# A change to a kernel

A Trainium2 kernel in raw Bass. Each change is traced through the code before it is run; then its result is given, and at the end why.

## The inputs

From the reference program:

~~~python
kernel_name = 'mk_conv_preact_d2_conv_nhwc256_r2_291665'
_drawn_inputs = setup_inputs
def setup_inputs(seed: int=0):
    np.random.seed(seed)
    _w = jnp.asarray
    def _rec_inputs():
        import jax
        import jax.numpy as jnp
        _gk = jax.random.key(seed)
        x = 7.22e-05 + 1 * jax.random.normal(jax.random.fold_in(_gk, 1), (32, 32, 32, 128), jnp.float32)
        return x
    x = _rec_inputs()
    def _L0_conv_setup():
        import jax, jax.numpy as jnp
        import numpy as np
        B, V, H, CIN, S = (32, 32, 32, 128, 128)
        key = jax.random.key(seed)
        k1, k2 = jax.random.split(key)
        x = jax.random.normal(k1, (B, V, H, CIN), dtype=jnp.float32)
        accumulators = jax.random.uniform(k2, (V, H, CIN, S), dtype=jnp.float32, minval=0.1, maxval=1.1)
        return {'x': x, 'accumulators': accumulators}
    _L0_conv_all = _L0_conv_setup()
    _L0_conv_in = {k: v for k, v in _L0_conv_all.items() if k in ('accumulators',)}
    del _L0_conv_all
    def _L1_conv_setup():
        import jax, jax.numpy as jnp
        import numpy as np
        NEG_SLOPE = 0.01
        LN_EPS = 1e-05
        L2_EPS = 1e-12
        key = jax.random.key(seed)
        ks = jax.random.split(key, 8)
        B, T, N, C = (16, 32, 32, 128)
        local_feat = jax.random.normal(ks[0], (B, T, N, C), dtype=jnp.float32)
        global_feat = jax.random.normal(ks[1], (B, C), dtype=jnp.float32)
        pos = jax.random.normal(ks[2], (B, T * N, 3), dtype=jnp.float32)
        adj_w = jax.random.normal(ks[3], (C, C), dtype=jnp.float32) * (1.0 / np.sqrt(C))
        affine_w = jax.random.normal(ks[4], (C, C), dtype=jnp.float32) * np.sqrt(2.0 / C)
        affine_b = jnp.zeros((C,), dtype=jnp.float32)
        ln_g = jnp.ones((C,), dtype=jnp.float32)
        ln_b = jnp.zeros((C,), dtype=jnp.float32)
        return {'local_feat': local_feat, 'global_feat': global_feat, 'pos': pos, 'adj_w': adj_w, 'affine_w': affine_w, 'affine_b': affine_b, 'ln_g': ln_g, 'ln_b': ln_b}
    _L1_conv_all = _L1_conv_setup()
    _L1_conv_in = {k: v for k, v in _L1_conv_all.items() if k in ('global_feat', 'pos', 'adj_w', 'affine_w', 'affine_b', 'ln_g', 'ln_b')}
    del _L1_conv_all
    return {'x': x, 'L0_conv_accumulators': _L0_conv_in['accumulators'], 'L1_conv_global_feat': _L1_conv_in['global_feat'], 'L1_conv_pos': _L1_conv_in['pos'], 'L1_conv_adj_w': _L1_conv_in['adj_w'], 'L1_conv_affine_w': _L1_conv_in['affine_w'], 'L1_conv_affine_b': _L1_conv_in['affine_b'], 'L1_conv_ln_g': _L1_conv_in['ln_g'], 'L1_conv_ln_b': _L1_conv_in['ln_b']}
def setup_inputs(seed=0):
    import zlib
    import numpy as np
    out = dict(_drawn_inputs(seed))
    spreads = {'L1_conv_affine_b': (0.0, 0.1), 'L1_conv_ln_g': (1.0, 0.2), 'L1_conv_ln_b': (0.0, 0.1)}
    factors = {}
    for name, (base, spread) in spreads.items():
        noise = np.random.default_rng([zlib.crc32(name.encode()), seed]).standard_normal(out[name].shape)
        drawn = base * np.exp(spread * noise) if base else spread * noise
        out[name] = jnp.asarray(drawn.astype(out[name].dtype))
    for name, factor in factors.items():
        out[name] = (out[name] * factor).astype(out[name].dtype)
    return out
~~~

## The kernel

This version passes the check below. Parts that the changes do not touch are left out, as marked.

~~~python
from contextlib import ExitStack
import concourse.bass as bass
import numpy as np
from concourse import mybir
F32 = mybir.dt.float32
F32R = mybir.dt.float32r
I32 = mybir.dt.int32
ALU = mybir.AluOpType
ACT = mybir.ActivationFunctionType
AX = mybir.AxisListType
P = 128
B = 32
NPOS = 1024
C = 128
G = 32
GC = C // G
Q = P // B
J = NPOS // Q
GN_EPS, LN_EPS, NORM_MIN, SLOPE, SHARP = 1e-5, 1e-5, 1e-12, 0.01, 5.0
CJ = 4
CW = CJ * C
NCH = J // CJ
WS = 4
ZS = 4
AHEAD = 3
U0 = 8
SP0 = 4
SP1 = NCH // U0
GPC = G // U0
TT = NPOS // P
HT = TT // 2
HW = HT * C
UN = 2 * TT
SB = 4
PB = 3
SLOT = [k % PB for k in range(UN - 1)] + [1]
SINCE = [next(d for d in range(1, UN) if SLOT[k - d] == SLOT[k]) for k in range(UN)]
LAG = 3
LIMIT = 64.0
def build(nc, x, acc, adj_w, aff_w, aff_b, ln_g, ln_b, stat_dram, out):
    ctx = ExitStack()
    with ctx:
        def sem(name):
            return ctx.enter_context(nc.semaphore(name))
        def sb(name, shape, dt=F32, c=ctx):
            return c.enter_context(nc.sbuf_tensor(name, shape, dt))
        X = sb("X", [P, J, C])
# ... lines 48 to 52 left out
        Whi = sb("Whi", [P, C], F32R)
        Wlo = sb("Wlo", [P, C], F32R)
        half_p = sb("half_p", [P, TT])
        half_n = sb("half_n", [P, G])
        MR = sb("MR", [P, 2, G])
        flag = sb("flag", [1, 1], I32)
        l0 = ExitStack()
        Wt = sb("Wt", [P, WS, Q, CJ, C], c=l0)
        Z = sb("Z", [P, ZS, CJ, C], c=l0)
        E = sb("E", [P, 2, CJ, C], c=l0)
        ET = sb("ET", [P, 2, CJ, C], c=l0)
        LP = sb("LP", [P, 2, CJ, C], c=l0)
        LS = sb("LS", [P, 2, CJ, C], c=l0)
        nmx = sb("nmx", [P, ZS, CJ], c=l0)
        st = sb("st", [P, SP1, G, 6], c=l0)
        dev = sb("dev", [P, G, SP1, 2], c=l0)
        gsum = sb("gsum", [P, G], c=l0)
        gvar = sb("gvar", [P, G], c=l0)
        col = sb("col", [P, 1], c=l0)
        mcol = sb("mcol", [P, 2], c=l0)
        ones = sb("ones", [P, B], c=l0)
        same_image = sb("same_image", [P, P], c=l0)
# ... lines 75 to 78 left out
        tok = sb("tok", [P, TT, C], c=l1)
# ... lines 80 to 82 left out
        uTh = sb("uTh", [P, 3, HW], F32R, l1)
# ... lines 84 to 89 left out
        hf = sb("hf", [P, HT, C], c=l1)
        OT = sb("OT", [P, HW], c=l1)
        Y = sb("Y", [P, 2, HT, C], c=l1)
        YQ = OT[:, :].rearrange("p (t c) -> p t c", c=C)
        mrb = sb("mrb", [P, 2, G], c=l1)
        n2 = sb("n2", [P, TT], c=l1)
        nrm = sb("nrm", [P, 2, TT], c=l1)
        junk = sb("junk", [P, 2, C], c=l1)
        rn = sb("rn", [P, TT], c=l1)
# ... lines 99 to 106 left out
        PS = ctx.enter_context(nc.psum_tensor("PS", [P, 8, 512], F32))
        TP = [PS[:, i, :] for i in (0, 1)]
        PP = [PS[:, i, :] for i in (2, 3)]
        SS = [PS[:, i, :] for i in (4, 5)]
        MISC = PS[:, 6, :]
        SL = [PS[:, i, :] for i in range(SB)]
        OO = [PS[:, i, :] for i in (4, 5)]
        WB = [PS[:, i, :] for i in (6, 7)]
# ... lines 115 to 118 left out
        s_ac = sem("s_ac")
# ... lines 120 to 125 left out
        s_st = sem("s_st")
        s_gs = sem("s_gs")
        s_gp = sem("s_gp")
        s_zc = sem("s_zc")
        s_z = sem("s_z")
        s_min = sem("s_min")
# ... lines 132 to 135 left out
        s_ln = sem("s_ln")
        s_lw = sem("s_lw")
        s_x1 = sem("s_x1")
        s_stout = sem("s_stout")
        s_mrb = sem("s_mrb")
        s_tok = sem("s_tok")
        s_free = sem("s_free")
        s_res = sem("s_res")
        s_out = [sem(f"s_out{i}") for i in (0, 1)]
        s_cent = sem("s_cent")
        s_gn = sem("s_gn")
# ... lines 147 to 149 left out
        s_rn = sem("s_rn")
        s_unit = sem("s_unit")
        s_T = sem("s_T")
# ... lines 153 to 157 left out
        s_uTl = sem("s_uTl")
# ... lines 159 to 185 left out
        g_tr = sem("g_tr")
        g_cp = sem("g_cp")
        g_av = sem("g_av")
        NST = 8
        NV = 5
        NCONST = 5 + 1 + 2 * Q - 1
        block = ctx.enter_context(nc.Block())
        out_v = out.rearrange("b (p t) c -> b p t c", t=TT)
        @block.sync
        def _(sp):
# ... lines 196 to 210 left out
            with sp.Fori(1, NCH // WS) as r:
                for slot in range(WS):
                    load_weights(r * WS + slot, slot, r * WS + slot - WS + 1, True)
            def gather(b):
                for q in range(Q):
                    r = q * B + b
                    sp.dma_start(tok[q * B:(q + 1) * B, :, :],
                                 X[r:r + 1, :, :].rearrange("o (p t) c -> o p (t c)", t=TT)).then_inc(s_tok, 16)
            def gather_stats(b):
                if b:
                    sp.wait_ge(s_gn, b)
                sp.dma_start(mrb[:, :, :], stat_dram[b:b + 1, :, :].broadcast_to([P, 2, G])).then_inc(s_mrb, 16)
            def gather_residual(b, e):
                if 2 * b + e:
                    sp.wait_ge(s_y4, 2 * b + e)
                for q in range(Q):
                    r = q * B + b
                    sp.dma_start(res[q * B:(q + 1) * B, :, :],
                                 X[r:r + 1, :, :].rearrange("o (p e t) c -> o p e (t c)", e=2, t=HT)[:, :, e, :])\
                        .then_inc(s_res, 16)
            def store(b, e):
                sp.wait_ge(s_y4, 2 * b + e + 1)
                sp.dma_start(out_v[b, :, e * HT:(e + 1) * HT, :], Y[:, e, :, :]).then_inc(s_out[e], 16)
            sp.wait_ge(s_x1, NCH)
            gather(0)
            gather_residual(0, 0)
            sp.wait_ge(s_gp, 2)
            sp.dma_start(stat_dram, MR[0:B, :, :]).then_inc(s_stout, 16)
            sp.wait_ge(s_stout, 16)
            gather_stats(0)
            sp.wait_ge(s_flag, 1)
            bounded = sp.value_load(flag[0:1, 0:1], min_val=0, max_val=1)
            with sp.If(bounded == 1):
                gather_stats(1)
                sp.wait_ge(s_T, 2)
                gather(1)
                for b in range(B):
                    if b + 2 < B:
                        gather_stats(b + 2)
# ... lines 250 to 257 left out
                gather_residual(B - 1, 1)
                store(B - 1, 1)
            with sp.Else():
                for b in range(B):
                    store(b, 0)
                    gather_residual(b, 1)
                    store(b, 1)
# ... lines 265 to 272 left out
        def _(pool):
# ... lines 274 to 281 left out
                n += 1
            assert n == NCONST
            def inverse_deviation(turn):
                pool.wait_ge(s_st, NST * (turn + 1))
                pool.tensor_tensor(MR[:, 1, :], gvar[:, :], half_n[:, :], ALU.pow).then_inc(s_gp, 1)
            def normalise(c, u, first):
                xc = X[:, bass.ds(c * CJ, CJ), :].rearrange("p j (g k) -> p j g k", k=GC)
                z = Z[:, u % ZS, :, :].rearrange("p j (g k) -> p j g k", k=GC)
                if not first:
                    pool.wait_ge(s_e, c - ZS + 1)
                pool.tensor_tensor(z, MR[:, 0, :].unsqueeze(1).unsqueeze(3).broadcast_to([P, CJ, G, GC]), xc,
                                   ALU.subtract).then_inc(s_zc, 1)
                pool.wait_ge(s_zc, c + 1)
                pool.tensor_tensor(z, z, MR[:, 1, :].unsqueeze(1).unsqueeze(3).broadcast_to([P, CJ, G, GC]),
                                   ALU.mult).then_inc(s_z, 1)
            inverse_deviation(0)
            pool.wait_ge(s_gp, 1)
            for c in range(ZS):
                normalise(c, c, True)
            with pool.Fori(1, NCH // ZS) as i:
                for u in range(ZS):
                    normalise(i * ZS + u, u, False)
            inverse_deviation(1)
            tok_g = tok[:, :, :].rearrange("p t (g k) -> p t g k", k=GC)
            def centre(b):
                t = tok_g
                pool.wait_ge(s_mrb, b * 16 + 16)
                pool.wait_ge(s_tok, b * (16 * Q) + 16 * Q)
                pool.tensor_tensor(t, t, mrb[:, 0, :].unsqueeze(1).unsqueeze(3).broadcast_to([P, TT, G, GC]),
                                   ALU.subtract).then_inc(s_cent, 1)
            def group_norm(b):
                t = tok_g
                pool.wait_ge(s_cent, b + 1)
                pool.tensor_tensor(t, t, mrb[:, 1, :].unsqueeze(1).unsqueeze(3).broadcast_to([P, TT, G, GC]),
                                   ALU.mult).then_inc(s_gn, 1)
            def root(b, s):
                pool.wait_ge(s_sqr, (b + 1) * TT)
                pool.tensor_tensor(nrm[:, s, :], n2[:, :], half_p[:, :], ALU.pow).then_inc(s_root, 1)
            def unit(b):
                pool.wait_ge(s_rn, b + 1)
                pool.tensor_tensor(tok[:, :, :], tok[:, :, :], rn[:, :].unsqueeze(2).broadcast_to([P, TT, C]),
                                   ALU.mult).then_inc(s_unit, 1)
            def squares(b, e):
                pool.wait_ge(s_last, b * 2 + (e + 1))
# ... lines 326 to 335 left out
                pool.wait_ge(s_res, (b * 2 + (e + 1)) * (16 * Q))
                pool.tensor_tensor(Y[:, e, :, :], Y[:, e, :, :], res[:, :, :], ALU.add).then_inc(s_y4, 1)
            def image(b, s, first=False, second=False, last=False, late=False):
                if not last:
                    unit(b + 1)
                if not (first or second):
                    add_residual(b - 2, 1)
                if not first:
                    squares(b - 1, 0)
                    inverse_sd(b - 1, 0)
                    add_beta(b - 1, 0)
                    add_residual(b - 1, 0)
                    squares(b - 1, 1)
                if not (last or late):
                    centre(b + 2)
                if not first:
                    inverse_sd(b - 1, 1)
                if not (last or late):
                    group_norm(b + 2)
                if not first:
                    add_beta(b - 1, 1)
                if not (last or late):
                    pool.wait_ge(s_h, b * 2 + 2)
                    root(b + 2, s)
            def attention():
                centre(0)
                group_norm(0)
                root(0, 0)
                unit(0)
                centre(1)
                group_norm(1)
                root(1, 1)
                image(0, 0, first=True)
                image(1, 1, second=True)
                with pool.Fori(1, B // 2 - 1) as i:
                    image(i * 2, 0)
                    image(i * 2 + 1, 1)
                image(B - 2, 0, late=True)
                image(B - 1, 1, last=True)
                add_residual(B - 2, 1)
                for e in (0, 1):
                    squares(B - 1, e)
                    inverse_sd(B - 1, e)
                    add_beta(B - 1, e)
                    add_residual(B - 1, e)
# ... lines 381 to 398 left out
        def _(act):
# ... lines 400 to 402 left out
            def exps(c, u):
                act.wait_ge(s_min, c + 1)
                for i in range(CJ):
                    last = act.activation(E[:, u % 2, i, :], Z[:, u % ZS, i, :], ACT.Exp,
                                          bias=nmx[:, u % ZS, i:i + 1], scale=-1.0)
                last.then_inc(s_e, 1)
            def logs(c, u, early=False):
                act.wait_ge(s_prod, c + 1)
                if early:
                    act.wait_ge(s_sq, 1)
                else:
                    act.wait_ge(s_x1, c - 1)
                act.activation(LP[:, u % 2, :, :], PP[u % 2].rearrange("p (i c) -> p i c", c=C), ACT.Ln)
                act.activation(LS[:, u % 2, :, :], SS[u % 2].rearrange("p (i c) -> p i c", c=C), ACT.Ln)\
                    .then_inc(s_ln, 1)
            def step(c, u, first=False, last=False):
# ... lines 419 to 433 left out
            for c in range(NCH - U0, NCH):
                step(c, c, last=c == NCH - 1)
            logs(NCH - 1, NCH - 1)
            def token_squares(b, tiles, first=False):
                act.wait_ge(s_gn, b + 1)
                if not first:
                    act.wait_ge(s_root, b)
                for t in tiles:
                    if t >= 2 or not first:
                        act.wait_ge(s_sqr, b * TT + (t - 1))
                    act.activation(junk[:, t % 2, :], tok[:, t, :], ACT.Square, accum_out=n2[:, t:t + 1])\
                        .then_inc(s_sqr, 1)
            def tokens_T(b, s, e, freed):
                act.wait_ge(s_T, b * 2 + (e + 1))
                if freed is not None:
                    act.wait_ge(*freed)
                act.activation(nT[:, e * HW:(e + 1) * HW], WB[e], ACT.Copy).then_inc(s_nT, 1)
                act.activation(nTh[:, s, e * HW:(e + 1) * HW], WB[e], ACT.Copy).then_inc(s_nTh, 1)
            def queries_T(b, s, e, freed=None):
                act.wait_ge(s_U, b * 2 + (e + 1))
                if freed is not None:
                    act.wait_ge(*freed)
                act.activation(uTh[:, e * (1 + s), :], WB[e], ACT.Copy).then_inc(s_uTh, 1)
# ... lines 457 to 473 left out
            def image(b, s, first=False, second=False, last=False, late=False):
                for k in range(UN):
                    unit_step(b, k, first)
                    if k == 3 and not last:
                        tokens_T(b + 1, 1 - s, 0, None if first else (s_log, b * UN))
                    if k == 4 and not first:
                        take_output(b - 1, 1, (s_av, b * UN))
                    if k == 6 and not first:
                        take_rows(b - 1, 1, first=second)
                    if k == 7 and not last:
                        queries_T(b + 1, 1 - s, 0, (s_log, b * UN + TT))
                    if k == 8 and not last:
                        tokens_T(b + 1, 1 - s, 1, None)
                    if k == 12:
                        take_output(b, 0, (s_av, b * UN + TT), first=first)
                    if k == 12 and not last:
                        queries_T(b + 1, 1 - s, 1)
                    if k == 15:
                        take_rows(b, 0, first=first)
                    if k in (13, 14) and not (last or late):
                        token_squares(b + 2, range(HT) if k == 13 else range(HT, TT))
            def prepare(b):
                for e in (0, 1):
                    tokens_T(b, 0, e, None)
                for e in (0, 1):
                    queries_T(b, 0, e)
            def attention():
                token_squares(0, range(TT), first=True)
                prepare(0)
                token_squares(1, range(TT))
                image(0, 0, first=True)
                image(1, 1, second=True)
                with act.Fori(1, B // 2 - 1) as i:
                    image(i * 2, 0)
                    image(i * 2 + 1, 1)
                image(B - 2, 0, late=True)
                image(B - 1, 1, last=True)
                take_output(B - 1, 1, (s_av, B * UN))
                take_rows(B - 1, 1)
# ... lines 513 to 540 left out
        def _(dve):
# ... lines 542 to 559 left out
            def piece_stats(m, pieces, groups):
                for g in groups:
                    last = dve.bn_stats(st[:, m, g, :] if isinstance(m, int) else st[:, bass.ds(m, 1), g, :],
                                        X[:, bass.ds(m * (J // pieces), J // pieces), g * GC:(g + 1) * GC])
                return last
            def statistics(turn, pieces):
                parts = st[:, 0:pieces, :, :].rearrange("p m g (e s) -> p g m e s", s=3)
                n = J // pieces * GC // 2
                d = dev[:, :, 0:pieces, :]
                at = NST * turn
                dve.wait_ge(s_bn, SP0 + SP1 * turn)
                dve.tensor_reduce(gsum[:, :], parts[:, :, :, :, 1], AX.XY, ALU.add).then_inc(s_st, 1)
                dve.wait_ge(s_gs, 2 * turn + 1)
                dve.tensor_scalar(MR[:, 0, :], MISC[:, 0:G], 1.0 / (2 * pieces * Q), None, ALU.mult).then_inc(s_st, 1)
                dve.wait_ge(s_st, at + 2)
                dve.tensor_tensor(d, parts[:, :, :, :, 1],
                                  MR[:, 0, :].unsqueeze(2).unsqueeze(3).broadcast_to([P, G, pieces, 2]),
                                  ALU.subtract).then_inc(s_st, 1)
                dve.wait_ge(s_st, at + 3)
                dve.tensor_tensor(d, d, d, ALU.mult).then_inc(s_st, 1)
                dve.wait_ge(s_st, at + 4)
                dve.tensor_reduce(gvar[:, :], d, AX.XY, ALU.add).then_inc(s_st, 1)
                dve.tensor_reduce(gsum[:, :], parts[:, :, :, :, 2], AX.XY, ALU.add).then_inc(s_st, 1)
                dve.wait_ge(s_st, at + 6)
                dve.scalar_tensor_tensor(out=gsum[:, :], in0=gvar[:, :], scalar=float(n), in1=gsum[:, :],
                                         op0=ALU.mult, op1=ALU.add).then_inc(s_st, 1)
                dve.wait_ge(s_gs, 2 * turn + 2)
                dve.tensor_scalar(gvar[:, :], MISC[:, G:2 * G], 1.0 / (NPOS * GC), GN_EPS, ALU.mult, ALU.add)\
                    .then_inc(s_st, 1)
            for m in range(SP0):
                dve.wait_ge(s_x[m], 16)
                piece_stats(m, SP0, range(G)).then_inc(s_bn, 1)
            statistics(0, SP0)
            def minima(c, u):
                dve.wait_ge(s_z, c + 1)
                dve.tensor_reduce(nmx[:, u % ZS, :], Z[:, u % ZS, :, :], AX.X, ALU.min).then_inc(s_min, 1)
            def result(c, u):
                dve.wait_ge(s_ln, c + 1)
                for i in range(CJ):
                    last = dve.scalar_tensor_tensor(out=LP[:, u % 2, i, :], in0=LP[:, u % 2, i, :],
                                                    scalar=nmx[:, u % ZS, i:i + 1], in1=LS[:, u % 2, i, :],
                                                    op0=ALU.subtract, op1=ALU.subtract)
                last.then_inc(s_lw, 1)
                dve.wait_ge(s_lw, c + 1)
                xc = X[:, bass.ds(c * CJ, CJ), :]
                dve.tensor_tensor(xc, LP[:, u % 2, :, :], xc, ALU.add).then_inc(s_x1, 1)
            for c in range(AHEAD):
                minima(c, c)
            def chunks(i, first=False, last=False):
                if not first:
                    dve.wait_ge(s_x1, i * U0)
                for u in range(U0):
                    if not (last and u + AHEAD >= U0):
                        minima(i * U0 + (u + AHEAD), u + AHEAD)
                    result(i * U0 + u, u)
                    if not first:
                        done = piece_stats(i - 1, SP1, range(u * GPC, (u + 1) * GPC))
                if not first:
                    done.then_inc(s_bn, 1)
            chunks(0, first=True)
            with dve.Fori(1, NCH // U0 - 1) as i:
                chunks(i)
            chunks(NCH // U0 - 1, last=True)
            dve.wait_ge(s_x1, NCH)
            piece_stats(SP1 - 1, SP1, range(G)).then_inc(s_bn, 1)
            statistics(1, SP1)
            def inverse_norms(b, s):
                dve.wait_ge(s_root, b + 1)
                dve.tensor_scalar(nrm[:, s, :], nrm[:, s, :], NORM_MIN, None, ALU.max).then_inc(s_nmax, 1)
                dve.wait_ge(s_nmax, b + 1)
                dve.reciprocal(rn[:, :], nrm[:, s, :]).then_inc(s_rn, 1)
            def tokens_lower(b, s, e):
                dve.wait_ge(s_nTh, b * 2 + (e + 1))
                dve.tensor_tensor(nTl[:, s, e * HW:(e + 1) * HW], WB[e],
                                  nTh[:, s, e * HW:(e + 1) * HW].bitcast(F32), ALU.subtract).then_inc(s_nTl, 1)
            def queries_lower(b, s, e):
                dve.wait_ge(s_uTh, b * 2 + (e + 1))
                dve.tensor_tensor(uTl[:, e * (1 + s), :], WB[e], uTh[:, e * (1 + s), :].bitcast(F32),
                                  ALU.subtract).then_inc(s_uTl, 1)
            def values(b, s, e, first=False):
                n = b * 2 + (e + 1)
                dve.wait_ge(s_H, n)
                if not first:
                    dve.wait_ge(s_hl, n - 1)
                for t in range(HT):
                    last = dve.scalar_tensor_tensor(out=hf[:, t, :], in0=WB[e][:, t * C:(t + 1) * C],
                                                    scalar=nrm[:, s, e * HT + t:e * HT + t + 1], in1=b1[:, :],
                                                    op0=ALU.mult, op1=ALU.add)
                last.then_inc(s_h, 1)
# ... lines 649 to 700 left out
            def image(b, s, first=False, last=False, late=False):
                for k in range(UN):
                    weights_lower(b, k)
                    if k == 0 and not first:
                        last_channel(b - 1, 0)
                    if k == 1 and not first:
                        values(b, s, 1)
# ... lines 708 to 737 left out
            def prepare(b, first):
                inverse_norms(b, 0)
                tokens_lower(b, 0, 0)
                tokens_lower(b, 0, 1)
                for e in (0, 1):
                    queries_lower(b, 0, e)
                    values(b, 0, e, first=first and e == 0)
                    values_parts(b, 0, e)
# ... lines 746 to 748 left out
                scale_rows(b, e)
                leaky(b, e)
            def attention():
                prepare(0, True)
                inverse_norms(1, 1)
                image(0, 0, first=True)
                image(1, 1)
                with dve.Fori(1, B // 2 - 1) as i:
                    image(i * 2, 0)
                    image(i * 2 + 1, 1)
                image(B - 2, 0, late=True)
                image(B - 1, 1, last=True)
                finish(B - 1, 0)
                finish(B - 1, 1)
# ... lines 763 to 784 left out
        def _(pe):
# ... lines 786 to 788 left out
            pe.wait_ge(s_sq, 1)
            pe.matmul(PP[1][0:B, 0:1], ones[:, :], col[:, :], start=True, stop=True).then_inc(s_norm, 1)
            def sum_quarters(turn):
                for h in (0, 1):
                    pe.wait_ge(s_st, NST * turn + (1, 7)[h])
                    pe.matmul(MISC[:, h * G:(h + 1) * G], same_image[:, :], gsum[:, :], start=True, stop=True)\
                        .then_inc(s_gs, 1)
            sum_quarters(0)
            def transposes(c, u, first=False):
# ... lines 798 to 817 left out
            def chunks(i, first=False, last=False):
                for u in range(U0):
                    if not (last and u == U0 - 1):
                        transposes(i * U0 + (u + 1), u + 1, first=first and u == 0)
                    products(i * U0 + u, u, i * (U0 // WS * 16) + (u // WS + 1) * 16, first=first and u < 2)
# ... lines 823 to 839 left out
            def queries(b, s, e):
                n = b * 2 + (e + 1)
                pe.wait_ge(s_nTl, n)
                pe.wait_ge(s_nT, n)
                h = slice(e * HW, (e + 1) * HW)
                three(WB[e], Whi[:, :], Wlo[:, :], nTh[:, s, h], nTl[:, s, h]).then_inc(s_U, 1)
            def values(b, e):
                n = b * 2 + (e + 1)
                pe.wait_ge(s_uTl, n)
                for t in range(HT):
                    k = e * HT + t
                    last = pe.matmul(WB[e][:, t * C:(t + 1) * C], nT[:, k * C:(k + 1) * C], Ac[:, :],
                                     start=True, stop=True)
                last.then_inc(s_H, 1)
# ... lines 854 to 859 left out
                last.then_inc(s_E, 1)
            def logits(b, s, k, first):
                e, m = divmod(k, TT)
                if not (first and k < SB):
                    pe.wait_ge(s_pl, b * UN + (k + 1 - SB))
                t, u = slice(m * C, (m + 1) * C), e * (1 + s)
                three(SL[k % SB], nTh[:, s, t], nTl[:, s, t], uTh[:, u, :], uTl[:, u, :]).then_inc(s_log, 1)
            def attend(b, s, k, first):
                e, m = divmod(k, TT)
                if m == 0 and not first:
                    pe.wait_ge(s_ot, b * 2 + (e - 1))
                if k == 0:
                    pe.wait_ge(s_hl, b * 2 + 1)
                if k == HT:
                    pe.wait_ge(s_hl, b * 2 + 2)
                pe.wait_ge(s_pl, b * UN + (k + 1))
                three(OO[e], hh[:, s, m, :], hl[:, s, m, :], Ph[:, SLOT[k], :], Pl[:, SLOT[k], :],
                      start=m == 0, stop=m == TT - 1).then_inc(s_av, 1)
            def image(b, s, first=False, last=False, late=False):
                for k in range(UN):
                    logits(b, s, k, first)
                    if k >= LAG:
                        attend(b, s, k - LAG, first)
                    elif not first:
                        attend(b - 1, 1 - s, UN + k - LAG, False)
                    if k == 0 and not first:
                        values(b, 1)
                    if k == 3 and not last:
                        transpose_tokens(b + 1, 0, (s_h, 1) if first else (s_y, b * 2 - 1))
                    if k == 6 and not first:
                        rows(b - 1, 1, (s_h, b * 2 + 2))
                    if k == 7 and not last:
                        queries(b + 1, 1 - s, 0)
                    if k == 8 and not last:
                        transpose_tokens(b + 1, 1, (s_h, 2) if first else (s_y, b * 2))
                    if k == 11 and not last:
                        values(b + 1, 0)
                    if k == 12 and not last:
                        queries(b + 1, 1 - s, 1)
                    if k == 15:
                        rows(b, 0, (s_y, b * 2 - 1) if last else (s_h, b * 2 + 3))
            def prepare(b, freed):
                for e in (0, 1):
                    transpose_tokens(b, e, freed)
                for e in (0, 1):
                    queries(b, 0, e)
                    values(b, e)
            def attention():
                prepare(0, None)
                image(0, 0, first=True)
                image(1, 1)
                with pe.Fori(1, B // 2 - 1) as i:
                    image(i * 2, 0)
                    image(i * 2 + 1, 1)
                image(B - 2, 0, late=True)
                image(B - 1, 1, last=True)
                for k in range(UN - LAG, UN):
                    attend(B - 1, 1, k, False)
                rows(B - 1, 1, (s_y, 2 * (B - 1)))
# ... lines 919 to 962 left out
def kernel(x, L0_conv_accumulators, L1_conv_global_feat, L1_conv_pos, L1_conv_adj_w, L1_conv_affine_w,
# ... lines 964 to 976 left out
    arrays = {k: np.ascontiguousarray(v) for k, v in arrays.items()}
    nc = bacc.Bacc("TRN2", target_bir_lowering=False, num_devices=1)
    ins = [nc.dram_tensor(k, v.shape, F32, kind="ExternalInput").ap() for k, v in arrays.items()]
    stat_dram = nc.dram_tensor("group_stats", (B, 2, G), F32, kind="Internal").ap()
    out = nc.dram_tensor("out", (B, NPOS, C), F32, kind="ExternalOutput").ap()
    build(nc, *ins, stat_dram, out)
    r = run_bass_kernel_spmd(nc, [arrays], core_ids=[0])
    return r.results[0]["out"].reshape(B, 32, 32, C)
~~~

## The check

Each version is built for the chip and then run in the instruction-level simulator with its race detector on. The run must end, and the outputs must be finite and agree with the reference within bounds. A version can fail by a data race, a semaphore race, a deadlock, NaN or inf, wrong values, a read of memory that it has not written, or a refusal by the build. The simulator fills memory that was never written with NaN and refuses most reads of bytes that still belong to an earlier tile. The race detector takes semaphore waits and drains, with what follows from them, as order. Queue order serves between TensorE's matmuls and transposes, except in the row-tile case below; on another engine it does not order a compute instruction's write after an earlier compute instruction's read, whatever the distance. It also counts as data races, when nothing orders them, two engines on one PSUM bank and 32-partition quadrant, reads included; two matmuls from different row tiles of one tiling mode into one bank and quadrant; and two Pool instructions in which different Q7 cores both read or both write the same 16 partitions, the cores being counted from each operand's start partition. A wait on an engine's compute instruction covers its earlier compute instructions. Most reads of SBUF or PSUM bytes last written under another tensor's name are refused, padding included.

## Change 1, to the kernel above

~~~diff
--- before.py
+++ after.py
@@ -14,19 +14,23 @@
 C = 128
 G = 32
 GC = C // G
+GQ = G // 4
 Q = P // B
 J = NPOS // Q
 GN_EPS, LN_EPS, NORM_MIN, SLOPE, SHARP = 1e-5, 1e-5, 1e-12, 0.01, 5.0
 CJ = 4
+HCJ = CJ // 2
 CW = CJ * C
 NCH = J // CJ
 WS = 4
 ZS = 4
-AHEAD = 3
+MS = 8
+AHEAD = 4
+BEHIND = 6
 U0 = 8
 SP0 = 4
 SP1 = NCH // U0
-GPC = G // U0
+USKIP = 2
 TT = NPOS // P
 HT = TT // 2
 HW = HT * C
@@ -37,7 +41,7 @@
 SINCE = [next(d for d in range(1, UN) if SLOT[k - d] == SLOT[k]) for k in range(UN)]
 LAG = 3
 LIMIT = 64.0
-def build(nc, x, acc, adj_w, aff_w, aff_b, ln_g, ln_b, stat_dram, out):
+def build(nc, x, acc, adj_w, aff_w, aff_b, ln_g, ln_b, out):
     ctx = ExitStack()
     with ctx:
         def sem(name):
@@ -53,7 +57,7 @@
         Whi = sb("Whi", [P, C], F32R)
         Wlo = sb("Wlo", [P, C], F32R)
         half_p = sb("half_p", [P, TT])
-        half_n = sb("half_n", [P, G])
+        half_n = sb("half_n", [P, GQ])
         MR = sb("MR", [P, 2, G])
         flag = sb("flag", [1, 1], I32)
         l0 = ExitStack()
@@ -63,11 +67,14 @@
         ET = sb("ET", [P, 2, CJ, C], c=l0)
         LP = sb("LP", [P, 2, CJ, C], c=l0)
         LS = sb("LS", [P, 2, CJ, C], c=l0)
-        nmx = sb("nmx", [P, ZS, CJ], c=l0)
+        nmx = sb("nmx", [P, MS, CJ], c=l0)
         st = sb("st", [P, SP1, G, 6], c=l0)
         dev = sb("dev", [P, G, SP1, 2], c=l0)
         gsum = sb("gsum", [P, G], c=l0)
         gvar = sb("gvar", [P, G], c=l0)
+        gown = sb("gown", [P, GQ], c=l0)
+        gpow = sb("gpow", [P, GQ], c=l0)
+        spread = sb("spread", [P, G], c=l0)
         col = sb("col", [P, 1], c=l0)
         mcol = sb("mcol", [P, 2], c=l0)
         ones = sb("ones", [P, B], c=l0)
@@ -90,6 +97,7 @@
         hf = sb("hf", [P, HT, C], c=l1)
         OT = sb("OT", [P, HW], c=l1)
         Y = sb("Y", [P, 2, HT, C], c=l1)
+        Y_tok = Y[:, :, :, :].rearrange("p e t c -> p (e t) c")
         YQ = OT[:, :].rearrange("p (t c) -> p t c", c=C)
         mrb = sb("mrb", [P, 2, G], c=l1)
         n2 = sb("n2", [P, TT], c=l1)
@@ -136,7 +144,7 @@
         s_ln = sem("s_ln")
         s_lw = sem("s_lw")
         s_x1 = sem("s_x1")
-        s_stout = sem("s_stout")
+        s_x1b = sem("s_x1b")
         s_mrb = sem("s_mrb")
         s_tok = sem("s_tok")
         s_free = sem("s_free")
@@ -186,7 +194,7 @@
         g_tr = sem("g_tr")
         g_cp = sem("g_cp")
         g_av = sem("g_av")
-        NST = 8
+        NST = 10
         NV = 5
         NCONST = 5 + 1 + 2 * Q - 1
         block = ctx.enter_context(nc.Block())
@@ -211,15 +219,15 @@
             with sp.Fori(1, NCH // WS) as r:
                 for slot in range(WS):
                     load_weights(r * WS + slot, slot, r * WS + slot - WS + 1, True)
-            def gather(b):
+            def gather(b, to=tok):
                 for q in range(Q):
                     r = q * B + b
-                    sp.dma_start(tok[q * B:(q + 1) * B, :, :],
+                    sp.dma_start(to[q * B:(q + 1) * B, :, :],
                                  X[r:r + 1, :, :].rearrange("o (p t) c -> o p (t c)", t=TT)).then_inc(s_tok, 16)
             def gather_stats(b):
                 if b:
                     sp.wait_ge(s_gn, b)
-                sp.dma_start(mrb[:, :, :], stat_dram[b:b + 1, :, :].broadcast_to([P, 2, G])).then_inc(s_mrb, 16)
+                sp.dma_start(mrb[:, :, :], MR[b:b + 1, :, :].unsqueeze(1).broadcast_to([1, P, 2, G])).then_inc(s_mrb, 16)
             def gather_residual(b, e):
                 if 2 * b + e:
                     sp.wait_ge(s_y4, 2 * b + e)
@@ -232,18 +240,16 @@
                 sp.wait_ge(s_y4, 2 * b + e + 1)
                 sp.dma_start(out_v[b, :, e * HT:(e + 1) * HT, :], Y[:, e, :, :]).then_inc(s_out[e], 16)
             sp.wait_ge(s_x1, NCH)
+            sp.wait_ge(s_x1b, NCH)
             gather(0)
-            gather_residual(0, 0)
-            sp.wait_ge(s_gp, 2)
-            sp.dma_start(stat_dram, MR[0:B, :, :]).then_inc(s_stout, 16)
-            sp.wait_ge(s_stout, 16)
+            sp.wait_ge(s_st, 2 * NST)
             gather_stats(0)
             sp.wait_ge(s_flag, 1)
             bounded = sp.value_load(flag[0:1, 0:1], min_val=0, max_val=1)
             with sp.If(bounded == 1):
+                gather(1, Y_tok)
                 gather_stats(1)
-                sp.wait_ge(s_T, 2)
-                gather(1)
+                gather_residual(0, 0)
                 for b in range(B):
                     if b + 2 < B:
                         gather_stats(b + 2)
@@ -258,6 +264,7 @@
                 gather_residual(B - 1, 1)
                 store(B - 1, 1)
             with sp.Else():
+                gather_residual(0, 0)
                 for b in range(B):
                     store(b, 0)
                     gather_residual(b, 1)
@@ -282,8 +289,8 @@
                 n += 1
             assert n == NCONST
             def inverse_deviation(turn):
-                pool.wait_ge(s_st, NST * (turn + 1))
-                pool.tensor_tensor(MR[:, 1, :], gvar[:, :], half_n[:, :], ALU.pow).then_inc(s_gp, 1)
+                pool.wait_ge(s_st, NST * turn + NST - 2)
+                pool.tensor_tensor(gpow[:, :], gown[:, :], half_n[:, :], ALU.pow).then_inc(s_gp, 1)
             def normalise(c, u, first):
                 xc = X[:, bass.ds(c * CJ, CJ), :].rearrange("p j (g k) -> p j g k", k=GC)
                 z = Z[:, u % ZS, :, :].rearrange("p j (g k) -> p j g k", k=GC)
@@ -294,32 +301,44 @@
                 pool.wait_ge(s_zc, c + 1)
                 pool.tensor_tensor(z, z, MR[:, 1, :].unsqueeze(1).unsqueeze(3).broadcast_to([P, CJ, G, GC]),
                                    ALU.mult).then_inc(s_z, 1)
+            def add_output(c, u):
+                xc = X[:, bass.ds(c * CJ + HCJ, HCJ), :]
+                pool.wait_ge(s_lw, c + 1)
+                pool.tensor_tensor(xc, LP[:, u % 2, HCJ:CJ, :], xc, ALU.add).then_inc(s_x1b, 1)
             inverse_deviation(0)
-            pool.wait_ge(s_gp, 1)
-            for c in range(ZS):
-                normalise(c, c, True)
-            with pool.Fori(1, NCH // ZS) as i:
+            pool.wait_ge(s_st, NST)
+            for c in range(2 * ZS):
+                normalise(c, c, c < ZS)
+                if c >= BEHIND:
+                    add_output(c - BEHIND, c - BEHIND)
+            with pool.Fori(2, NCH // ZS) as i:
                 for u in range(ZS):
                     normalise(i * ZS + u, u, False)
+                    add_output(i * ZS + (u - BEHIND), u - BEHIND)
+            for c in range(NCH - BEHIND, NCH):
+                add_output(c, c)
             inverse_deviation(1)
-            tok_g = tok[:, :, :].rearrange("p t (g k) -> p t g k", k=GC)
-            def centre(b):
-                t = tok_g
+            def by_group(t):
+                return t.rearrange("p t (g k) -> p t g k", k=GC)
+            def centre(b, t=tok[:, :, :]):
+                t = by_group(t)
                 pool.wait_ge(s_mrb, b * 16 + 16)
                 pool.wait_ge(s_tok, b * (16 * Q) + 16 * Q)
                 pool.tensor_tensor(t, t, mrb[:, 0, :].unsqueeze(1).unsqueeze(3).broadcast_to([P, TT, G, GC]),
                                    ALU.subtract).then_inc(s_cent, 1)
-            def group_norm(b):
-                t = tok_g
+            def group_norm(b, t=tok[:, :, :]):
+                t = by_group(t)
                 pool.wait_ge(s_cent, b + 1)
                 pool.tensor_tensor(t, t, mrb[:, 1, :].unsqueeze(1).unsqueeze(3).broadcast_to([P, TT, G, GC]),
                                    ALU.mult).then_inc(s_gn, 1)
             def root(b, s):
                 pool.wait_ge(s_sqr, (b + 1) * TT)
                 pool.tensor_tensor(nrm[:, s, :], n2[:, :], half_p[:, :], ALU.pow).then_inc(s_root, 1)
-            def unit(b):
+            def unit(b, t=tok[:, :, :], freed=None):
                 pool.wait_ge(s_rn, b + 1)
-                pool.tensor_tensor(tok[:, :, :], tok[:, :, :], rn[:, :].unsqueeze(2).broadcast_to([P, TT, C]),
+                if freed is not None:
+                    pool.wait_ge(*freed)
+                pool.tensor_tensor(tok[:, :, :], t, rn[:, :].unsqueeze(2).broadcast_to([P, TT, C]),
                                    ALU.mult).then_inc(s_unit, 1)
             def squares(b, e):
                 pool.wait_ge(s_last, b * 2 + (e + 1))
@@ -336,7 +355,9 @@
                 pool.wait_ge(s_res, (b * 2 + (e + 1)) * (16 * Q))
                 pool.tensor_tensor(Y[:, e, :, :], Y[:, e, :, :], res[:, :, :], ALU.add).then_inc(s_y4, 1)
             def image(b, s, first=False, second=False, last=False, late=False):
-                if not last:
+                if first:
+                    unit(1, Y_tok, (s_T, 2))
+                elif not last:
                     unit(b + 1)
                 if not (first or second):
                     add_residual(b - 2, 1)
@@ -358,12 +379,9 @@
                     pool.wait_ge(s_h, b * 2 + 2)
                     root(b + 2, s)
             def attention():
-                centre(0)
-                group_norm(0)
+                centre(1, Y_tok)
                 root(0, 0)
-                unit(0)
-                centre(1)
-                group_norm(1)
+                group_norm(1, Y_tok)
                 root(1, 1)
                 image(0, 0, first=True)
                 image(1, 1, second=True)
@@ -404,7 +422,7 @@
                 act.wait_ge(s_min, c + 1)
                 for i in range(CJ):
                     last = act.activation(E[:, u % 2, i, :], Z[:, u % ZS, i, :], ACT.Exp,
-                                          bias=nmx[:, u % ZS, i:i + 1], scale=-1.0)
+                                          bias=nmx[:, u % MS, i:i + 1], scale=-1.0)
                 last.then_inc(s_e, 1)
             def logs(c, u, early=False):
                 act.wait_ge(s_prod, c + 1)
@@ -412,6 +430,7 @@
                     act.wait_ge(s_sq, 1)
                 else:
                     act.wait_ge(s_x1, c - 1)
+                    act.wait_ge(s_x1b, c - 1)
                 act.activation(LP[:, u % 2, :, :], PP[u % 2].rearrange("p (i c) -> p i c", c=C), ACT.Ln)
                 act.activation(LS[:, u % 2, :, :], SS[u % 2].rearrange("p (i c) -> p i c", c=C), ACT.Ln)\
                     .then_inc(s_ln, 1)
@@ -434,14 +453,14 @@
             for c in range(NCH - U0, NCH):
                 step(c, c, last=c == NCH - 1)
             logs(NCH - 1, NCH - 1)
-            def token_squares(b, tiles, first=False):
+            def token_squares(b, tiles, first=False, t_=tok):
                 act.wait_ge(s_gn, b + 1)
                 if not first:
                     act.wait_ge(s_root, b)
                 for t in tiles:
                     if t >= 2 or not first:
                         act.wait_ge(s_sqr, b * TT + (t - 1))
-                    act.activation(junk[:, t % 2, :], tok[:, t, :], ACT.Square, accum_out=n2[:, t:t + 1])\
+                    act.activation(junk[:, t % 2, :], t_[:, t, :], ACT.Square, accum_out=n2[:, t:t + 1])\
                         .then_inc(s_sqr, 1)
             def tokens_T(b, s, e, freed):
                 act.wait_ge(s_T, b * 2 + (e + 1))
@@ -474,6 +493,9 @@
             def image(b, s, first=False, second=False, last=False, late=False):
                 for k in range(UN):
                     unit_step(b, k, first)
+                    if k == 0 and first:
+                        queries_T(0, 0, 1)
+                        token_squares(1, range(HT, TT), t_=Y_tok)
                     if k == 3 and not last:
                         tokens_T(b + 1, 1 - s, 0, None if first else (s_log, b * UN))
                     if k == 4 and not first:
@@ -499,8 +521,10 @@
                     queries_T(b, 0, e)
             def attention():
                 token_squares(0, range(TT), first=True)
-                prepare(0)
-                token_squares(1, range(TT))
+                for e in (0, 1):
+                    tokens_T(0, 0, e, None)
+                queries_T(0, 0, 0)
+                token_squares(1, range(HT), t_=Y_tok)
                 image(0, 0, first=True)
                 image(1, 1, second=True)
                 with act.Fori(1, B // 2 - 1) as i:
@@ -569,7 +593,7 @@
                 at = NST * turn
                 dve.wait_ge(s_bn, SP0 + SP1 * turn)
                 dve.tensor_reduce(gsum[:, :], parts[:, :, :, :, 1], AX.XY, ALU.add).then_inc(s_st, 1)
-                dve.wait_ge(s_gs, 2 * turn + 1)
+                dve.wait_ge(s_gs, 3 * turn + 1)
                 dve.tensor_scalar(MR[:, 0, :], MISC[:, 0:G], 1.0 / (2 * pieces * Q), None, ALU.mult).then_inc(s_st, 1)
                 dve.wait_ge(s_st, at + 2)
                 dve.tensor_tensor(d, parts[:, :, :, :, 1],
@@ -583,37 +607,51 @@
                 dve.wait_ge(s_st, at + 6)
                 dve.scalar_tensor_tensor(out=gsum[:, :], in0=gvar[:, :], scalar=float(n), in1=gsum[:, :],
                                          op0=ALU.mult, op1=ALU.add).then_inc(s_st, 1)
-                dve.wait_ge(s_gs, 2 * turn + 2)
-                dve.tensor_scalar(gvar[:, :], MISC[:, G:2 * G], 1.0 / (NPOS * GC), GN_EPS, ALU.mult, ALU.add)\
-                    .then_inc(s_st, 1)
+                dve.wait_ge(s_gs, 3 * turn + 2)
+                for q in range(Q):
+                    rows, own = slice(q * B, (q + 1) * B), slice(G + q * GQ, G + (q + 1) * GQ)
+                    last = dve.tensor_scalar(gown[rows, :], MISC[rows, own], 1.0 / (NPOS * GC), GN_EPS,
+                                             ALU.mult, ALU.add)
+                last.then_inc(s_st, 1)
+                dve.wait_ge(s_gp, turn + 1)
+                for q in range(Q):
+                    rows, own = slice(q * B, (q + 1) * B), slice(q * GQ, (q + 1) * GQ)
+                    last = dve.tensor_copy(spread[rows, own], gpow[rows, :])
+                last.then_inc(s_st, 1)
+                dve.wait_ge(s_gs, 3 * turn + 3)
+                dve.tensor_copy(MR[:, 1, :], MISC[:, 2 * G:3 * G]).then_inc(s_st, 1)
+            dve.memset(spread[:, :], 0.0).then_inc(s_ac, 1)
+            dve.wait_ge(s_ac, 8)
             for m in range(SP0):
                 dve.wait_ge(s_x[m], 16)
                 piece_stats(m, SP0, range(G)).then_inc(s_bn, 1)
             statistics(0, SP0)
             def minima(c, u):
                 dve.wait_ge(s_z, c + 1)
-                dve.tensor_reduce(nmx[:, u % ZS, :], Z[:, u % ZS, :, :], AX.X, ALU.min).then_inc(s_min, 1)
+                dve.tensor_reduce(nmx[:, u % MS, :], Z[:, u % ZS, :, :], AX.X, ALU.min).then_inc(s_min, 1)
             def result(c, u):
                 dve.wait_ge(s_ln, c + 1)
                 for i in range(CJ):
                     last = dve.scalar_tensor_tensor(out=LP[:, u % 2, i, :], in0=LP[:, u % 2, i, :],
-                                                    scalar=nmx[:, u % ZS, i:i + 1], in1=LS[:, u % 2, i, :],
+                                                    scalar=nmx[:, u % MS, i:i + 1], in1=LS[:, u % 2, i, :],
                                                     op0=ALU.subtract, op1=ALU.subtract)
                 last.then_inc(s_lw, 1)
                 dve.wait_ge(s_lw, c + 1)
-                xc = X[:, bass.ds(c * CJ, CJ), :]
-                dve.tensor_tensor(xc, LP[:, u % 2, :, :], xc, ALU.add).then_inc(s_x1, 1)
+                xc = X[:, bass.ds(c * CJ, HCJ), :]
+                dve.tensor_tensor(xc, LP[:, u % 2, 0:HCJ, :], xc, ALU.add).then_inc(s_x1, 1)
             for c in range(AHEAD):
                 minima(c, c)
             def chunks(i, first=False, last=False):
-                if not first:
-                    dve.wait_ge(s_x1, i * U0)
                 for u in range(U0):
                     if not (last and u + AHEAD >= U0):
                         minima(i * U0 + (u + AHEAD), u + AHEAD)
                     result(i * U0 + u, u)
-                    if not first:
-                        done = piece_stats(i - 1, SP1, range(u * GPC, (u + 1) * GPC))
+                    if not first and u >= USKIP:
+                        if u == USKIP:
+                            dve.wait_ge(s_x1, i * U0)
+                            dve.wait_ge(s_x1b, i * U0)
+                        share = [(v * G) // (U0 - USKIP) for v in (u - USKIP, u - USKIP + 1)]
+                        done = piece_stats(i - 1, SP1, range(*share))
                 if not first:
                     done.then_inc(s_bn, 1)
             chunks(0, first=True)
@@ -621,6 +659,7 @@
                 chunks(i)
             chunks(NCH // U0 - 1, last=True)
             dve.wait_ge(s_x1, NCH)
+            dve.wait_ge(s_x1b, NCH)
             piece_stats(SP1 - 1, SP1, range(G)).then_inc(s_bn, 1)
             statistics(1, SP1)
             def inverse_norms(b, s):
@@ -628,6 +667,19 @@
                 dve.tensor_scalar(nrm[:, s, :], nrm[:, s, :], NORM_MIN, None, ALU.max).then_inc(s_nmax, 1)
                 dve.wait_ge(s_nmax, b + 1)
                 dve.reciprocal(rn[:, :], nrm[:, s, :]).then_inc(s_rn, 1)
+            def first_group_norm():
+                t = tok[:, :, :].rearrange("p t (g k) -> p t g k", k=GC)
+                dve.wait_ge(s_mrb, 16)
+                dve.wait_ge(s_tok, 16 * Q)
+                dve.tensor_tensor(t, t, mrb[:, 0, :].unsqueeze(1).unsqueeze(3).broadcast_to([P, TT, G, GC]),
+                                  ALU.subtract).then_inc(s_cent, 1)
+                dve.wait_ge(s_cent, 1)
+                dve.tensor_tensor(t, t, mrb[:, 1, :].unsqueeze(1).unsqueeze(3).broadcast_to([P, TT, G, GC]),
+                                  ALU.mult).then_inc(s_gn, 1)
+            def first_unit():
+                dve.wait_ge(s_rn, 1)
+                dve.tensor_tensor(tok[:, :, :], tok[:, :, :], rn[:, :].unsqueeze(2).broadcast_to([P, TT, C]),
+                                  ALU.mult).then_inc(s_unit, 1)
             def tokens_lower(b, s, e):
                 dve.wait_ge(s_nTh, b * 2 + (e + 1))
                 dve.tensor_tensor(nTl[:, s, e * HW:(e + 1) * HW], WB[e],
@@ -701,6 +753,13 @@
             def image(b, s, first=False, last=False, late=False):
                 for k in range(UN):
                     weights_lower(b, k)
+                    if k == 0 and first:
+                        queries_lower(0, 0, 1)
+                    if k in (1, 2) and first:
+                        values(0, 0, k - 1, first=k == 1)
+                        values_parts(0, 0, k - 1)
+                    if k == 2 and first:
+                        inverse_norms(1, 1)
                     if k == 0 and not first:
                         last_channel(b - 1, 0)
                     if k == 1 and not first:
@@ -749,8 +808,12 @@
                 scale_rows(b, e)
                 leaky(b, e)
             def attention():
-                prepare(0, True)
-                inverse_norms(1, 1)
+                first_group_norm()
+                inverse_norms(0, 0)
+                first_unit()
+                for e in (0, 1):
+                    tokens_lower(0, 0, e)
+                queries_lower(0, 0, 0)
                 image(0, 0, first=True)
                 image(1, 1)
                 with dve.Fori(1, B // 2 - 1) as i:
@@ -789,9 +852,9 @@
             pe.wait_ge(s_sq, 1)
             pe.matmul(PP[1][0:B, 0:1], ones[:, :], col[:, :], start=True, stop=True).then_inc(s_norm, 1)
             def sum_quarters(turn):
-                for h in (0, 1):
-                    pe.wait_ge(s_st, NST * turn + (1, 7)[h])
-                    pe.matmul(MISC[:, h * G:(h + 1) * G], same_image[:, :], gsum[:, :], start=True, stop=True)\
+                for h, (step, t) in enumerate(((1, gsum), (7, gsum), (9, spread))):
+                    pe.wait_ge(s_st, NST * turn + step)
+                    pe.matmul(MISC[:, h * G:(h + 1) * G], same_image[:, :], t[:, :], start=True, stop=True)\
                         .then_inc(s_gs, 1)
             sum_quarters(0)
             def transposes(c, u, first=False):
@@ -882,6 +945,10 @@
                         attend(b, s, k - LAG, first)
                     elif not first:
                         attend(b - 1, 1 - s, UN + k - LAG, False)
+                    if k == 0 and first:
+                        queries(0, 0, 1)
+                    if k in (1, 2) and first:
+                        values(0, k - 1)
                     if k == 0 and not first:
                         values(b, 1)
                     if k == 3 and not last:
@@ -905,7 +972,9 @@
                     queries(b, 0, e)
                     values(b, e)
             def attention():
-                prepare(0, None)
+                for e in (0, 1):
+                    transpose_tokens(0, e, None)
+                queries(0, 0, 0)
                 image(0, 0, first=True)
                 image(1, 1)
                 with pe.Fori(1, B // 2 - 1) as i:
@@ -977,8 +1046,7 @@
     arrays = {k: np.ascontiguousarray(v) for k, v in arrays.items()}
     nc = bacc.Bacc("TRN2", target_bir_lowering=False, num_devices=1)
     ins = [nc.dram_tensor(k, v.shape, F32, kind="ExternalInput").ap() for k, v in arrays.items()]
-    stat_dram = nc.dram_tensor("group_stats", (B, 2, G), F32, kind="Internal").ap()
     out = nc.dram_tensor("out", (B, NPOS, C), F32, kind="ExternalOutput").ap()
-    build(nc, *ins, stat_dram, out)
+    build(nc, *ins, out)
     r = run_bass_kernel_spmd(nc, [arrays], core_ids=[0])
     return r.results[0]["out"].reshape(B, 32, 32, C)
~~~

### Trace

1. Hunks in the diff's order:
 - Constants: `GQ=8`, `HCJ=2`, `MS=8`, `AHEAD` 3→4, `BEHIND=6`, `USKIP=2`; `stat_dram` dropped.
 - SBUF: `half_n` narrowed, `nmx` 8 slots, new `gown`, `gpow`, `spread`, view `Y_tok` of `Y`.
 - Semaphores: `s_stout` out, `s_x1b` in, `NST` 8→10.
 - SP: `gather(b, to)`, `gather_stats` reads `MR`, `s_gp` wait becomes `s_st`, `gather(1, Y_tok)` loses its `s_T` wait, `gather_residual(0,0)` later.
 - Pool: `inverse_deviation` on `gown`→`gpow`, `add_output`, `centre/group_norm/unit` with another tile.
 - ACT: `nmx` slot, `logs` waits `s_x1b`, `token_squares` on `Y_tok`, the second `queries_T` of `prepare` moved into image 0.
 - DVE: statistics steps 8 to 10, `spread` memset, halved `result`, shares of `bn_stats`, `first_group_norm`, `first_unit`, moved work.
 - PE: third `sum_quarters` matmul into bank 6, moved `queries`/`values`.

2. Statistics counts. Per turn the DVE increments `s_st` for gsum, mean, d, d², gvar, gsum, gsum, gown, spread, MR: 10 = `NST`. Pool waits `NST*turn + NST - 2` = 8 and 18, after gown. PE waits +1, +7, +9; `s_gs` ends at 3 and 6, and the DVE waits 1, 2, 3, then 4, 5, 6. Pool's `s_gp` 1 and 2 are met in turn. Counts agree.

3. Does `spread` hold written bytes everywhere? `dve.memset(spread[:, :], 0.0)` fills it, and block q then goes to columns 8q to 8q+7 of rows 32q to 32q+31. `same_image` sums the four quarters of an image, so each column gets one power plus zeros. In turn 1 the diagonal is rewritten after the wait for `s_gs` 3. All inputs and outputs of each copy start in one quadrant. The memset waits on itself through `s_ac` 8; the earlier `s_ac` increments are in left-out lines, so that count stays open.

4. Bank 6: does the DVE read `MISC` while PE writes it? The third matmul waits `s_st` 9, after the DVE's gown reads (8). The final copy waits `s_gs` 3·turn+3. No overlap.

5. Pool loop. `NCH`=64. Trips c=0..7: `add_output(0)` at c=6, `add_output(1)` at c=7. `Fori(2, 16)`, first trip i=2: c=8..11, outputs 2..5; last trip i=15: c=60..63, outputs 54..57. The tail does 58..63. Total 64. The slot `u-BEHIND` runs -6..-3, whose Python remainder mod 2 is 0,1,0,1, the parity of c-6. Right slots.

6. Can these waits cycle? `logs(c)` needs `s_x1b` c-1, so `add_output(c-2)`, which follows `normalise(c+4)`, which needs `s_e` c+1, that is `exps(c)`, whose products feed `logs(c)` anyway. `minima(c+4)` before `result(c)` needs that same normalise. At chunk i, u=2, the DVE waits `s_x1b` 8i: `add_output(8i-1)` follows `normalise(8i+5)`, which needs `exps(8i+1)`; its minimum is issued. At the end, `add_output(55)` follows `normalise(61)`, also free. `step` is left out, but the printed dependences hold no cycle.

7. Slot reuse. `minima(c+4)` overwrites `nmx` slot of c-4. ACT's read is covered by `s_e` through normalise; the DVE's own read by `dve.wait_ge(s_lw, c + 1)` in `result(c-4)`. With 4 slots c+4 would hit the live c; 8 avoids that. `LP` of c-2 is freed by both `s_x1` and `s_x1b` waits in `logs`.

8. `bn_stats` shares: 32v//6 gives 0,5,10,16,21,26,32, covering all 32 groups; the waits cover both halves of X for the earlier piece. `s_bn` gets 7 from chunks and 1 at the end, on top of 4: 12, as waited.

9. `gather_stats(0)` now follows `sp.wait_ge(s_st, 2 * NST)`, after both planes of `MR` are written. The source has one partition with a repeated dimension of 128; a repeated source is allowed by the Trainium skill's DMA page. For b=1 the wait `s_gn` 1 covers the DVE's last read of `mrb`.

10. Who reads and writes `s_tok`? `gather(b)` issues four DMAs, each `.then_inc(s_tok, 16)`, so 64 per image. The DVE's `first_group_norm` does `dve.wait_ge(s_tok, 16 * Q)`, that is 64, and then rewrites `tok`. Before the change SP held `gather(1)` behind `sp.wait_ge(s_T, 2)`; `s_T` comes from transposes of image 0's tokens, so the earlier wait for 64 had long passed. The diff removes that wait.

11. Does another wait take its place? SP's new order is `gather(0)`; `wait s_st 20`; `gather_stats(0)`; `wait s_flag 1`; load `flag`; `gather(1, Y_tok)`. SP never waits on `s_tok`. `s_st` 20 comes from the DVE's `statistics(1, SP1)`, whose inputs are X, PE sums and Pool's power: no read of `tok`, no wait on `s_tok`. `s_flag`'s producer is partly unseen, but SP, and the printed DVE `attention()` that holds the wait for 64, are reached only with the branch on `flag`; the printed consumers of `s_tok` are `first_group_norm` and Pool's `centre`, both in the attention path. `gather_stats(1)`'s `s_gn` 1 would have ordered it, yet it now stands after `gather(1, Y_tok)`.

12. So up to eight DMAs add to `s_tok`, up to 128 in all, while the DVE waits for 64. Could the queue order of SP save this? The Trainium skill's DMA page says completion is not first-in-first-out per issuing engine, and that two DMAs in flight sharing one semaphore can pass a wait early through the later one's completions. Counted on `s_tok` alone, some increments of `gather(1)` can meet the wait while part of `gather(0)` is outstanding; whether the DVE's wait for `s_mrb` 16 ahead of it excludes that is not traced here. The typical delay of the statistics tail does not settle it; time is not order.

13. Remaining shared counters. `s_cent` and `s_gn` are incremented first by the DVE, then by Pool. Pool's `centre(1)` needs `s_mrb` 32, which needs `s_gn` 1, after the DVE's use; ordered. `s_unit` likewise: Pool's `unit(1)` waits `s_T` 2, after the DVE's unit. `s_res`: `gather_residual` still chains on `s_y4`.

14. Is `Y_tok` free in time? ACT's `tokens_T(1, ...)` at k=3 waits `s_T` 3, after `unit(1)` has read `Y_tok`; `take_rows` comes at k=15. Its body is left out, though the place is late enough.

15. Moved PE and DVE work in image 0: `queries(0,0,1)` at k=0 needs `s_nTl` 2 (WB[1] emptied); `values(0,0)` at k=1 needs `s_uTl` 1; `values(0,1)` at k=2 needs `s_uTl` 2; the transposes at k=3 need `s_h` 1. `inverse_norms(1,1)` rewrites `rn` after the chain `s_unit`→`s_T`→`s_nTh` has covered `first_unit`. These close.

16. Weighing: space, counts, slots and loops hold as printed; the `s_ac` 8 count is open. The one fault found is in steps 10 to 12, and only a likely one: there is no order between the issue of `gather(1, Y_tok)` and the wait `s_tok` ≥ 64. If it is a defect, it exists on every schedule, though values may come out right. The forecast is a semaphore race on `s_tok`.

Verdict before the run: it fails with a semaphore race (chance of passing: 9 in 100).

### Result

The version read memory that it had not written, or went out of bounds.

~~~text
RuntimeError: Attempt to read data for sbuf tensor uTh (id: 42) accessed memory that's potentially conflicting with
  - Wt (line 50, 
~~~

## Trying a fix

The message names a read of `uTh` (id: 42) that meets bytes of `Wt`; it is cut after `(line 50, `. The change's PE `attention()` issues `queries(0, 0, 0)` and then image 0. There `logits(0, 0, 0, True)` skips its only wait, for `s_pl`, and reads `uTh[:, 0, :]` and `uTl[:, 0, :]`. ACT fills `uTh` after `s_U` 1, DVE fills `uTl` after `s_uTh` 1. The removed `prepare(0, None)` had `values` wait for `s_uTl`; `values(0, 0)` now comes at k=1, one logit late. PE needs `s_uTl` 1 before image 0; a wait inside `logits` would repeat for every unit. `values(0, 1)` at k=2 covers slot 1 before k=8. SP's dropped `s_T` wait may have lost order likewise: `gather(1, Y_tok)` gets a wait for `s_tok` 64 first, as steps 10 to 12 argue.

~~~diff
--- before.py
+++ after.py
@@ -248,4 +248,5 @@
             bounded = sp.value_load(flag[0:1, 0:1], min_val=0, max_val=1)
             with sp.If(bounded == 1):
+                sp.wait_ge(s_tok, 16 * Q)
                 gather(1, Y_tok)
                 gather_stats(1)
@@ -976,4 +977,5 @@
                     transpose_tokens(0, e, None)
                 queries(0, 0, 0)
+                pe.wait_ge(s_uTl, 1)
                 image(0, 0, first=True)
                 image(1, 1)
~~~

`s_uTl` 1 follows ACT's write of `uTh` and DVE's write of `uTl`, and both need only the `queries(0, 0, 0)` already issued, so no cycle forms. The `s_tok` wait counts exactly the four DMAs of `gather(0)`; the increments of `gather(1)` then follow those that DVE counts. No space or increment is added. The remaining risk is the `s_ac` 8 count, and reuse of `Y` or `LP` in left-out lines. A pass is more likely than not. Chance of passing: 82 in 100.

The patched version passed the check.

The pass confirms that both waits together suffice in the simulator; the patched version was not run on a chip. The PE wait cures the read. "one logit late" is false: `logits` for k=0 and k=1 both precede `values(0, 0)`. Nor need a wait in `logits` "repeat for every unit"; a guard on `first and k == 0` prevents that. The SP wait orders the issue of the second gather after the first has landed. It is a precaution; the count on `s_tok` does not need it, for the reason given below. The body of `three`, through which `logits` reads `uTh`, is left out, so that link rests on its arguments.

## Why change 1 failed

The deciding rule is the check's: most reads of SBUF or PSUM bytes last written under another tensor's name are refused. Before the change, the waits in PE's `prepare(0, None)` put both operands ahead of every `logits`. A chip could read stale bytes there too: the Trainium skill's architecture page says that engines synchronize only through semaphores. That was not run.

The trace in hindsight. Step 15 went wrong. It checked `queries(0,0,1)`, `values(0,0)` and `values(0,1)` for what they wait on, and ended "These close". It did not ask which other instructions had relied on the waits that moved with them, and never visited `logits(b, s, k, first)`, which the loop issues ahead of them. The guard `if not (first and k < SB)` should have prompted that question.

Steps 10 to 12 expect a semaphore race on `s_tok`, which is not what stopped the run. The failing run reported no such race. Step 16's "The one fault found" left out the fault that stopped the run.

To carry over. When a prologue is moved into a loop body, list each wait it performed and check, for every operand that the wait covered, each instruction on that engine that now comes before the wait's new place, above all where a `first` flag skips its own wait.
